# A change to a kernel

A Trainium2 kernel in raw Bass. Each change is traced through the code before it is run; then its result is given, and at the end why.

## The inputs

From the reference program:

~~~python
kernel_name = 'mk_gps_d2_gnn_r8_309ef2'
~~~

The reference program's inputs, by name, type and shape:

~~~text
x: float32 [1250, 1024]
src: int32 [20000]
dst: int32 [20000]
edge_type_2: int32 [20000]
L0_gnn_W: float32 [1024, 1024]
L0_gnn_b: float32 [1024]
L0_mix_W_qkv: float32 [1024, 3072]
L0_mix_gamma: float32 [1024]
L0_mix_beta: float32 [1024]
L0_mix_W_out: float32 [1024, 1024]
L0_mix_b_out: float32 [1024]
L0_ffn_w_gate: int32 [384, 1024]
L0_ffn_w_up: int32 [384, 1024]
L0_ffn_w_down: int32 [1024, 384]
L1_gnn_ln_weight: float32 [1024]
L1_gnn_W_rel: float32 [2, 1024, 286]
L1_gnn_W_root: float32 [1024, 286]
L1_gnn_conv_bias: float32 [286]
L1_gnn_wo_weight: float32 [286, 1024]
L1_mix_w_qkv: float32 [3072, 1024]
L1_mix_w_out: float32 [1024, 1024]
L1_mix_b_out: float32 [1024]
L1_ffn_Wg: float32 [1024, 8]
L1_ffn_W1: float32 [8, 1024, 256]
L1_ffn_b1: float32 [8, 256]
L1_ffn_W2: float32 [8, 256, 1024]
L1_ffn_b2: float32 [8, 1024]
~~~

## The kernel

This version passes the check below. Parts that the changes do not touch are left out, as marked.

~~~python
from contextlib import ExitStack
import numpy as np
import concourse.bass as bass
from concourse import mybir
F32 = mybir.dt.float32
F16 = mybir.dt.float16
I16 = mybir.dt.int16
I32 = mybir.dt.int32
U32 = mybir.dt.uint32
ALU = mybir.AluOpType
ACT = mybir.ActivationFunctionType
AX = mybir.AxisListType
NODES, DIM, EDGES = 1250, 1024, 20000
TN, NT = 128, 10
NP = TN * NT
LAST = NODES - TN * (NT - 1)
KD = DIM // 128
HEADS, DH = 16, 64
PAIRS = HEADS // 2
# ... lines 20 to 29 left out
EP, ET = 125, EDGES // 125
ST = 256
NB = NT * NREL
HN, HP = NODES // 2, NP // 2
NBK = 2 * NB
NST = 118
BW = HN + 1
GK = 8
LAG = 2
OUTS_AT = [5 * u // 2 + 1 for u in range(4 * NT)]
assert NST * ST >= EDGES + NBK * (ST - 1) - ST + 1 and NST % 2 == 0 and NBK % GK == 0
XS, WS, QS, VS, OS0 = 2.0**10, 2.0**8, 2.0**3, 2.0**6, 2.0**6
PS = QS * QS * DH**0.5
# ... lines 43 to 52 left out
    at, out = 0, {}
# ... lines 54 to 66 left out
    def link(self, ins):
        ins.then_inc(self.sem, 1)
        self.local += 1
        self.eng.wait_ge(self.sem, self.value())
# ... lines 71 to 78 left out
def build_program(nc, A, out):
    with ExitStack() as ctx:
# ... lines 81 to 94 left out
        def sb(name, shape, dt):
            return ctx.enter_context(nc.sbuf_tensor(name, shape, dt))
        def sem(name):
            return ctx.enter_context(nc.semaphore(name))
        SCR, S1 = 40960, 10240
# ... lines 100 to 105 left out
        R0, R2, R1 = part(0, SCR + 10240), part(SCR + 10240, 40960), part(SCR + 51200, 40960)
        WR = region("WR", 12288 + 4 * 6144)
        SR = region("SR", S1 + 29000)
        XTh, XTl = R0(0, F16, KD, NP), R0(20480, F16, KD, NP)
        OT0h, OT0l = R2(0, F16, KD, NP), R2(20480, F16, KD, NP)
        X = R1(0, F32, NT, DIM, parts=TN)
        O0 = X
        O1 = R2(0, F32, NT, DIM, parts=TN)
        wst, wsti = WR(0, F32, 3072), WR(0, I32, 3072)
        wh = [WR(12288 + 12288 * s, F16, 3072) for s in range(2)]
        wl = [WR(12288 + 12288 * s + 6144, F16, 3072) for s in range(2)]
        z = [SR(5120 * s, F32, NP, parts=TN) for s in range(2)]
        bcast = [R0(SCR + 4096 * s, F32, DIM, parts=TN) for s in range(2)]
# ... lines 119 to 126 left out
        ei = SR(S1 + 18432, I32, 3, ET, parts=EP)
        blki = SR(S1 + 18432 + 1920 + 1920, I32, ET, parts=EP)
        srcf, keyf, blkf, posf = (SR(S1 + 18432 + 1920 + 640 * j, F32, ET, parts=EP) for j in range(4))
        rec = SR(S1 + 22912, F32, ET, 2, parts=EP)
        pos = SR(S1 + 24192, U32, ET, parts=EP)
        minus = SR(S1 + 24832, F32, NST * ST * 2 // 128)
# ... lines 133 to 139 stand in the diff
        st_id, st_col = SR(S1 + 27776, F32, 1, parts=EP), SR(S1 + 27780, I32, 1, parts=EP)
        Bc = R0(0, I16, NB, NP, parts=TN)
        es = SR(S1, F32, NST // 2, 4, 2)
# ... lines 143 to 147 left out
        bias_g = SR(S1 + 21496, F32, DIM, parts=TN)
# ... lines 149 to 151 left out
        G0 = R2(0, F16, 2, NT, DIM, parts=TN)
        bias_o = WR(8192, F32, DIM, parts=TN)
        G0h, G0l = R2(0, F16, NT, DIM, parts=TN), R2(20480, F16, NT, DIM, parts=TN)
# ... lines 155 to 157 left out
        z1 = [SR(S1 + 5120, F32, DIM, parts=TN), SR(S1 + 20480, F32, DIM, parts=TN)]
# ... lines 159 to 190 left out
        iota_q, before, ones_h, iota_t, ids_h = (c16[:, 0:128], c16[:, 128:256], c16[:, 256:384], c16[:, 384:412],
                                                 c16[:, 412:432])
# ... lines 193 to 237 left out
        pt = ctx.enter_context(nc.psum_tensor("pt", [128, 2, 2, 512], F32))
# ... lines 239 to 249 left out
        w_loaded = sem("w_loaded")
        w_float = sem("w_float")
        w_split = sem("w_split")
        w_high = sem("w_high")
        w0_high = sem("w0_high")
        slot_begun = sem("slot_begun")
# ... lines 256 to 271 left out
        e_total = sem("e_total")
        e_sums = sem("e_sums")
        e_based = sem("e_based")
        e_mask, st_made, st_moved = sem("e_mask"), sem("st_made"), sem("st_moved")
        e_pos = sem("e_pos")
# ... lines 277 to 323 left out
        def load(eng, n, dst, src):
            if not isinstance(n, int) or n > 0:
                eng.wait_ge(w_split, n)
            eng.dma_start(dst, src).then_inc(w_loaded, 16)
# ... lines 328 to 355 left out
        def norm_stats(ch, i, tile, parts=None):
# ... lines 357 to 369 left out
        def turn_lows(dve, stage, i, s, hi, lo, scale):
            dve.wait_ge(turn_hi, i + (H0[stage] + 1))
            nc.vector.scalar_tensor_tensor(nodes_of(lo, i), turn_view(s), scale, nodes_of(hi, i),
                                           ALU.mult, ALU.subtract).then_inc(turn_lo, 1)
        def norm_dve(dve, ch, stage, hi, lo, scale, src=X):
# ... lines 375 to 379 left out
        def norm_one(act, stage, i, src=X, signal=None, to=z):
            act.wait_ge(st_ready, NORM0[stage] + i + 1)
            nc.scalar.activation(to[i % 2][:, 0:DIM], src[:, i], ACT.Identity, bias=nbias[:, i:i + 1],
                                 scale=rstd[:, i:i + 1]).then_inc(signal or z_ready, 1)
        def copy_one(act, stage, i, hi, scale):
            act.wait_ge(turn_done, TURN0[stage] + i + 1)
            nc.scalar.activation(nodes_of(hi, i), turn_view(i % 2), ACT.Copy, scale=scale).then_inc(turn_hi, 1)
        def norm_act(act, stage, hi, scale, src=X):
# ... lines 388 to 409 left out
        def gemm_nodes(pe, n, T, b, s, xh, xl, nk, width, chunks, kparts=None, tiles=range(NT)):
            pe.wait_ge(w_split, n + 1)
            kp = kparts or [128] * nk
            Wh, Wl = (w[s][:, 0:nk * width * chunks].rearrange("p (k n) -> p k n", k=nk) for w in (wh, wl))
            for i in tiles:
                for c in range(chunks):
# ... lines 416 to 421 left out
                    if t == 0:
                        x.then_inc(slot_begun, 1)
                    m.then_inc(mm_done, 1)
        def unit(pe, n, t, o, xh, xl, i):
            pe.wait_ge(w_split, n + 1)
# ... lines 427 to 429 left out
            if t % NT == 0:
                x.then_inc(slot_begun, 1)
# ... lines 432 to 438 left out
        def gemm_features(pe, T, b, Wh, Wl, xh, xl, begin=False):
            for c, (off, w) in enumerate(CH):
# ... lines 441 to 443 left out
                if begin and c == 0:
                    x.then_inc(slot_begun, 1)
# ... lines 446 to 462 left out
        def qk_tile(p):
            return TILE0["mix0"] + (p // 2 + 1) * NT + 6 * p + 6 * NT * max(p - 1, 0)
        def v0_pe_one(pe, d, T, i):
            n = SLOT0["mix0_qkv"] + 3 * d
            pe.wait_ge(w_split, n + 1)
            W = [w[n % 2][:, 0:2048].rearrange("p (k n) -> p k n", k=KD) for w in (wh, wl)]
# ... lines 469 to 472 left out
            if i == 0:
                a.then_inc(slot_begun, 1)
            b.then_inc(mm_done, 1)
        def v0_pe(pe, d, T):
            for i in range(NT):
                v0_pe_one(pe, d, T, i)
        def v0_act_one(act, d, T, i):
            act.wait_ge(mm_done, T + i + 1)
            nc.scalar.activation(Vst[d % 2][:, i, :, 0:DH],
                                 ps[0:TN, (T + i) % 4, 0:256].rearrange("p (h d) -> p h d", h=4), ACT.Copy,
                                 scale=VS / (XS * WS)).then_inc(hi_done, 1)
# ... lines 484 to 500 stand in the diff
                v0_act_one(act, d, T, i)
                if i == 1:
                    weights_high(act, 3 * d + 1)
        def v0_dve_one(dve, d, T, i):
            dve.wait_ge(hi_done, T + i + 1)
            nc.vector.scalar_tensor_tensor(
                Vst[d % 2][:, i, :, DH:128], ps[0:TN, (T + i) % 4, 0:256].rearrange("p (h d) -> p h d", h=4),
                VS / (XS * WS), Vst[d % 2][:, i, :, 0:DH], ALU.mult, ALU.subtract).then_inc(evac, 1)
# ... lines 509 to 517 stand in the diff
            for j in range(2):
                for c, (off, w) in enumerate(CH):
                    t = 3 * j + c
                    wait_ring(pe, T + t)
                    a, b = three(ps[:, (T + t) % 4, 0:w], [(W[0][:, k, j], W[1][:, k, j], XTh[:, k, off:off + w],
                                                            XTl[:, k, off:off + w]) for k in range(KD)])
# ... lines 524 to 529 stand in the diff
                    t = 3 * j + c
                    act.wait_ge(mm_done, T + (t + 1))
                    nc.scalar.activation(QK[p % 2][2 * j][:, off:off + w], ps[:, (T + t) % 4, 0:w], ACT.Copy,
                                         scale=QS / (XS * WS)).then_inc(hi_done, 1)
                    if t == 1:
                        weights_high(act, 3 * (p // 2) + 2 + p % 2)
        def qk0_dve_one(dve, p, T, t):
            j, c = divmod(t, 3)
            off, w = CH[c]
            dve.wait_ge(hi_done, T + (t + 1))
            nc.vector.scalar_tensor_tensor(QK[p % 2][2 * j + 1][:, off:off + w], ps[:, (T + t) % 4, 0:w],
                                           QS / (XS * WS), QK[p % 2][2 * j][:, off:off + w],
                                           ALU.mult, ALU.subtract).then_inc(evac, 1)
# ... lines 543 to 548 stand in the diff
        NGR = 3 * PAIRS
        def attn_tile(p):
            return TILE0["mix0"] + NT + 12 + 66 * p + NT * ((p + 1) // 2) if p < PAIRS - 1 else TILE0["gnn0"] - 60
        UNITS = [(c, kb) for c in range(3) for kb in range(NT)]
        NU = len(UNITS)
        FOLD_AT = (6, 18, 27)
        def score_bank(T, j):
            first = T % 4 // 2
            slot = (first, 2, 1 - first)[j % 3]
            return pt[:, 1] if slot == 2 else ps[:, 2 * slot:2 * slot + 2]
        def attn_pe(pe, p, T, s):
# ... lines 560 to 618 left out
        def attn_act(act, p, T, s):
# ... lines 620 to 632 left out
            if p == PAIRS - 1:
# ... lines 634 to 636 left out
        def acc_act(act, g):
# ... lines 638 to 641 left out
            nc.scalar.activation(oth[g // 3 % 2][:, off:off + w], pt[:, 0, g % 2, 0:w], ACT.Copy,
                                 scale=1.0 / (PS * VS)).then_inc(acc_hi, 1)
        def acc_dve(dve, g):
            off, w = CH[g % 3]
            dve.wait_ge(acc_hi, g + 1)
            nc.vector.scalar_tensor_tensor(otl[g // 3 % 2][:, off:off + w], pt[:, 0, g % 2, 0:w], 1.0 / (PS * VS),
                                           oth[g // 3 % 2][:, off:off + w], ALU.mult, ALU.subtract).then_inc(acc_out, 1)
        def fold_act(act, g):
            act.wait_ge(fold_done, g + 1)
            p, at = g // 3, tiles_of(g % 3)
# ... lines 652 to 658 stand in the diff
                nc.vector.scalar_tensor_tensor(Pl[u][0:r, :, 0:w], score_bank(T, j)[0:r, :, 0:w], 0.0, Ph[u][0:r, :, 0:w],
# ... lines 660 to 667 stand in the diff
            T = TILE0["mix0"] + NT + 6
            for p in range(PAIRS):
                if p + 1 < PAIRS:
                    if p % 2 == 1:
                        values(eng, (p + 1) // 2, T)
                        T += NT
                    heads(eng, p + 1, T)
                    T += 6
                attn(eng, p, T, p % 2)
                T += 6 * NT
        def pairs1(eng, first, second, chain=None, per=0):
            T0 = TILE0["mix1"]
            first(0, T0, T0, 0)
            with eng.Fori(0, PAIRS // 2 - 1) as j:
# ... lines 682 to 687 left out
            if chain:
                chain.leave(PAIRS // 2 - 1)
            p = PAIRS - 2
# ... lines 691 to 708 left out
        def _(pe):
            pe.wait_ge(const_ready, 1)
            T0 = TILE0["mix0"]
            for i in range(NT + LAG):
# ... lines 713 to 716 left out
                    turn8(i % 2)
                if i >= LAG:
# ... lines 719 to 732 stand in the diff
                    g_unit(pe, u)
                pe.wait_ge(z_ready, Z0["lnO"] + i + 1)
# ... lines 735 to 739 left out
            for st in range(NST):
                s, b = st // 2 % 3, st % 3
                if st >= 3:
                    pe.wait_ge(rows_out, st - 2)
                for q in range(2):
                    pe.wait_ge(oh_ready, st * 2 + q + 1)
                    at = st % 2 * 2 + q
# ... lines 747 to 750 left out
                if st in OUTS_AT:
                    u = OUTS_AT.index(st)
# ... lines 753 to 781 left out
            def ffn_up(u, h):
# ... lines 783 to 785 left out
                pe.wait_ge(w_split, n + 1)
# ... lines 787 to 791 left out
                if h == 0 and (i, c) in ((0, 0), (1, 1), (2, 0)):
                    x.then_inc(slot_begun, 1)
# ... lines 794 to 865 left out
            def qkv1(p, T, b, s):
                pe.wait_ge(w_split, p + (SLOT0["mix1_qkv"] + 1))
# ... lines 868 to 1027 left out
        def _(act):
            T0 = TILE0["mix0"]
            def first_high(n):
                act.wait_ge(w_loaded, 16 * n + 16)
                nc.scalar.activation(wh[n][:, 0:2048], wst[:, 0:2048], ACT.Copy, scale=WS).then_inc(w0_high, 1)
# ... lines 1033 to 1049 left out
            def g_high(u):
# ... lines 1051 to 1053 left out
                nc.scalar.activation(gstage[u % 4][:, 0], gtmp[u % 2], ACT.Copy, scale=GS).then_inc(g_hi, 1)
            for i in range(2):
                norm(i)
            weights_high(act, 13)
            for i in range(NT):
# ... lines 1059 to 1061 left out
                nc.scalar.activation(nodes_of(OT0h, i), turn_view(i % 2), ACT.Copy, scale=OS0).then_inc(turn_hi, 1)
                if i + 2 < NT:
                    norm(i + 2)
                if i in (2, 5, 7):
                    weights_high(act, 14 + i // 3)
            act.wait_ge(mm_done, TILE0["mix0_out"])
            nc.scalar.activation(Bc[:, 0:NT].rearrange("p a b -> p (a b)").bitcast(F32),
                                 kvs[:, 0, 0:1].to_broadcast([128, NT * NP // 2]), ACT.Copy).then_inc(bc_clear, 1)
            for r in range(4):
                act.wait_ge(g_saved[r], 16 * NT)
            for st in range(NST):
                act.wait_ge(oh_used, st * 2 + 2)
                if st >= 4:
# ... lines 1075 to 1081 stand in the diff
                    i = j * 2 + s
                    act.wait_ge(t_ready, i + 1)
                    act.wait_ge(mm_done, i * 2 + (T0 - 2))
                    nc.scalar.activation(ATh[s], t32, ACT.Copy).then_inc(at_hi, 1)
# ... lines 1086 to 1091 left out
            for u in range(9):
# ... lines 1093 to 1097 left out
                nc.scalar.activation(sg[u % 2][:, 0:w], ps[:, T % 4, 0:w], ACT.Silu,
                                     scale=1.0 / (127.0 * XS)).then_inc(sg_ready, 1)
# ... lines 1100 to 1115 left out
            for r in range(NREL):
                for i in range(NT):
# ... lines 1118 to 1122 left out
                    nc.scalar.activation(Hh[r][:, i, 0:FF], ps[0:TN, T % 4, 0:FF], ACT.Copy,
                                         scale=rn[:, 1, i:i + 1]).then_inc(h_hi, 1)
            def counts_high(q, r):
                act.wait_ge(c_loaded[r], q * 16 + 16)
                act.wait_ge(mm_done, q * 4 + (TILE0["gnn1"] + 3 * NT + 2 * r - 2))
                nc.scalar.activation(Bh[r], Bi[r], ACT.Copy).then_inc(c_hi, 1)
# ... lines 1129 to 1139 left out
            for i in range(NT):
                act.wait_ge(turn_done, r0 + i + 1)
                nc.scalar.activation(yTh[:, :, i * TN:(i + 1) * TN], turn_view(i % 2, 3), ACT.Copy,
                                     scale=YS).then_inc(turn_hi, 1)
            def soft(T, b, E, s, view):
# ... lines 1145 to 1148 left out
                nc.scalar.activation(view(er[e]), view(ps[:, b % 4, :]), ACT.Relu,
                                     scale=1.0 / (XS * WS)).then_inc(e_relu, 1)
# ... lines 1151 to 1157 left out
            def copy3(i):
# ... lines 1159 to 1161 left out
                nc.scalar.activation(XM[i % 3][0].rearrange("p (b k) n -> p b k n", b=2), turn_view(i % 2), ACT.Copy,
                                     scale=XS).then_inc(turn_hi, 1)
            for i in range(NT):
# ... lines 1165 to 1171 left out
                nc.scalar.activation(xr[i % 2][:, 0], z[i % 2][:, 0:DIM], ACT.Copy, scale=XS).then_inc(xr_hi, 1)
# ... lines 1173 to 1176 left out
            def rows_hi(t):
# ... lines 1178 to 1180 left out
                nc.scalar.activation(xT[t % 2][:, 0], pth[t % 2][:, 0], ACT.Copy).then_inc(xt_hi, 1)
            def up_hi(t):
# ... lines 1183 to 1185 left out
                nc.scalar.activation(hr[t % 2][:, 0], ps[:, 0, 0:HE], ACT.Relu, scale=1.0 / (XS * WS)).then_inc(u_hi, 1)
            def hidden_hi(t):
# ... lines 1188 to 1190 left out
                nc.scalar.activation(hT[t % 2][:, 0], psh16[:, 0:256].rearrange("p (k n) -> p k n", k=2),
                                     ACT.Copy).then_inc(ht_hi, 1)
            def y_first(t):
# ... lines 1194 to 1196 left out
                nc.scalar.activation(yo[t % 3][:, 0:512], ps[:, 2, :], ACT.Copy,
                                     scale=sc[:, t:t + 1]).then_inc(y_out[0], 1)
# ... lines 1199 to 1212 left out
        def _(pool):
# ... lines 1214 to 1238 left out
            def split_begin(n, width, scale):
                if not isinstance(n, int) or n >= 2:
                    pool.wait_ge(slot_begun, n)
                if scale == 1.0:
                    pool.wait_ge(w_float, n - SLOT0["ffn_up"] + 1)
                else:
                    pool.wait_ge(w_loaded, 16 * n + 16)
# ... lines 1246 to 1254 left out
            def split_low(s, width):
                g.tensor_tensor(wl[s][:, 0:width], wst[:, 0:width], wh[s][:, 0:width], ALU.subtract).then_inc(w_split, 1)
            def split(n, s, width, scale=WS):
# ... lines 1258 to 1260 left out
                if scale != 1.0:
                    split_scale(width)
                split_high(s, width)
                split_low(s, width)
# ... lines 1265 to 1273 left out
            def add_bias(n, bias):
                pool.wait_ge(b_loaded, 16 * n)
                for i in range(NT):
                    g.tensor_tensor(X[:, i], X[:, i], bias, ALU.add).then_inc(x_biased, 1)
            for i in range(NT):
                norm_scale(pool, ch, "ln0", i)
            def piece(p):
                s = p % 2
                pool.wait_ge(pw_loaded[s], 16 * (p // 2) + 16)
                ch.link(g.tensor_tensor(pst[s], pst[s], units[:, 2:3].to_broadcast([128, PIECE]), ALU.mult))
                if p >= 2:
# ... lines 1285 to 1295 stand in the diff
                if n == 4:
                    pool.wait_ge(e_pos, 1)
                    pool.wait_ge(e_clear, 16)
                for t in range(max(n - 4, 0) * ET // 8, max(n - 3, 0) * ET // 8):
                    g.indirect_dma_start(edges_d, bass.IndirectOffsetOnAxis(pos[:, t:t + 1], 0),
                                         rec[:, t, :], None).then_inc(e_moved, 16)
# ... lines 1302 to 1308 stand in the diff
            def scale(i):
                norm_scale(pool, ch, "lnO", i)
            def gain(i):
                v = z[i % 2][:, 0:DIM]
                pool.wait_ge(z_normed, i + 1)
                g.tensor_tensor(v, v, bcast[0], ALU.mult).then_inc(z_gained, 1)
            scale(0)
            scale(1)
            gain(0)
            pool.wait_ge(fold_out, NGR)
# ... lines 1319 to 1330 stand in the diff
            pool.wait_ge(deg_ready, 1)
            g.tensor_tensor(deg[:, 0], deg[:, 0], halves[:, :], ALU.pow).then_inc(dis_ready, 1)
            for i in range(NT):
                pool.wait_ge(at_hi, i + 1)
                g.tensor_tensor(ATl[i % 2], t32, ATh[i % 2], ALU.subtract).then_inc(at_lo, 1)
# ... lines 1336 to 1338 left out
                g.tensor_tensor(X[:, i], X[:, i], bias_o, ALU.add).then_inc(x_biased, 1)
# ... lines 1340 to 1344 left out
                if i == 4:
                    split_low(0, 2048)
# ... lines 1347 to 1349 left out
                if i == 7:
                    split_low(1, 2048)
            norm_scale(pool, ch, "ln1", NT - 1)
            split(22, 0, 2048, scale=1.0)
            split(23, 1, 3072, scale=1.0)
            def residual(i):
                pool.wait_ge(z_ready, Z0["ln2"] + i + 1)
                g.tensor_tensor(X[:, i], X[:, i], z[i % 2][:, 0:DIM], ALU.add).then_inc(zx_added, 1)
# ... lines 1358 to 1412 left out
        def _(sp):
            def x_rows(i):
                return A["x"][i * TN:i * TN + rows_of(i)]
            for i in range(NT):
                if i == NT - 1:
                    sp.wait_ge(const_ready, 1)
                sp.dma_start(X[0:rows_of(i), i], x_rows(i)).then_inc(xr_loaded[i], 16)
                if i == 1:
                    load(sp, 0, wst[:, 0:2048], A["w_mix0"][0])
            for j, n in enumerate(("src", "dst", "edge_type_2")):
                sp.dma_start(ei[:, j], A[n].rearrange("(p t) -> p t", p=EP)).then_inc(e_loaded, 16)
# ... lines 1424 to 1441 left out
            def load_scale():
                sp.wait_ge(p_used, 60 * (PAIRS - 1))
                for j, n in enumerate(("L0_mix_gamma", "L0_mix_beta")):
                    sp.dma_start(bcast[j], A[n].unsqueeze(0).to_broadcast([TN, DIM])).then_inc(b_loaded, 16)
# ... lines 1446 to 1471 left out
            sp.wait_ge(e_moved, 16 * ET)
            sp.dma_start(bias_g, A["L0_gnn_b"].unsqueeze(0).to_broadcast([TN, DIM])).then_inc(gb_loaded, 16)
            sp.wait_ge(b_loaded, 32)
            sp.dma_start(bias_o, A["L0_mix_b_out"].unsqueeze(0).to_broadcast([TN, DIM])).then_inc(b_loaded, 16)
# ... lines 1476 to 1478 left out
            for i in range(NT):
# ... lines 1480 to 1488 left out
                sp.dma_start(X[0:rows_of(i), i], x_rows(i)).then_inc(xr_loaded[i], 16)
# ... lines 1490 to 1508 left out
            sp.wait_ge(w_split, SLOT0["gnn1_out"])
            sp.dma_start(wst, A["w_gnn1_out"]).then_inc(w_loaded, 16)
# ... lines 1511 to 1522 left out
            sp.dma_start(bcast[1], A["L1_mix_b_out"].unsqueeze(0).to_broadcast([TN, DIM])).then_inc(b_loaded, 16)
# ... lines 1524 to 1537 left out
            for i in range(NT):
                sp.wait_ge(evac, TILE0["mix1_out"] + 3 * NT + i + 1)
                sp.dma_start(out[i * TN:i * TN + rows_of(i)], X[0:rows_of(i), i]).then_inc(stored, 16)
# ... lines 1541 to 1554 left out
        def _(dve):
            v = nc.vector
            ch = Chain(dve, dve_chain)
            def stt(o, a, scalar, b, op0, op1):
                return v.scalar_tensor_tensor(o, a, scalar, b, op0, op1)
            ch.link(v.memset(tick[:, :], 0.0))
            T0 = TILE0["mix0"]
            def stat(i):
                dve.wait_ge(xr_loaded[i], 16)
                norm_stats(ch, i, X[:, i])
            def edge_keys():
# ... lines 1566 to 1571 left out
                ch.link(stt(keyf, blkf, float(NREL), keyf, ALU.mult, ALU.add))
                ch.link(v.tensor_scalar(posf, rec[:, :, 1], float(HN), None, ALU.is_ge))
                ch.link(stt(keyf, keyf, 2.0, posf, ALU.mult, ALU.add))
                ch.link(stt(rec[:, :, 1], posf, -float(HN), rec[:, :, 1], ALU.mult, ALU.add))
                ch.link(stt(rec[:, :, 0], blkf, -float(TN), srcf, ALU.mult, ALU.add))
            def first_low(n):
                dve.wait_ge(w0_high, n + 1)
                stt(wl[n][:, 0:2048], wst[:, 0:2048], WS, wh[n][:, 0:2048], ALU.mult, ALU.subtract).then_inc(w_split, 1)
# ... lines 1580 to 1582 left out
            def mark(c):
                v.tensor_tensor(mask[:, c], keyf.unsqueeze(1).to_broadcast([EP, GK, ET]),
                                key_ids[:, c * GK:(c + 1) * GK].unsqueeze(2).to_broadcast([EP, GK, ET]), ALU.is_equal
                                ).then_inc(e_mask, 1)
            def count(c):
                dve.wait_ge(e_mask, c + 1)
# ... lines 1589 to 1601 stand in the diff
                    if i + 3 < NT:
                        stat(i + 3)
                if i == NT - 2:
# ... lines 1605 to 1612 left out
            for c in range(1, 4):
                mark(c)
            qk0_dve_one(dve, 0, T0, 1)
# ... lines 1616 to 1621 stand in the diff
            qk0_dve_one(dve, 0, T0, 4)
            count(3)
            qk0_dve_one(dve, 0, T0, 5)
            count(4)
            groups = [small[:, j].rearrange("p (a b) -> p a b", b=GK) for j in range(2)]
            ch.link(v.tensor_copy(groups[1], cum[:, :, :, ET - 1]))
            ch.link(v.tensor_copy(groups[0][:, :, 0:1], groups[1][:, :, 0:1]))
            v.tensor_tensor(groups[0][:, :, 1:GK], groups[1][:, :, 1:GK], groups[1][:, :, 0:GK - 1],
                            ALU.subtract).then_inc(e_total, 1)
            def edge_bases():
                dve.wait_ge(e_sums, 1)
                ch.link(v.tensor_scalar(smalli, pt[0:EP, 0, 1, 0:NBK], float(ST - 1), None, ALU.add))
                ch.link(v.tensor_scalar(smalli, smalli, ST.bit_length() - 1, None, ALU.logical_shift_right))
                ch.link(v.tensor_copy(small[:, 2], smalli))
                ch.link(v.tensor_tensor_scan(small[:, 3], small[:, 2], small[:, 2], 0.0, ALU.add, ALU.max))
                ch.link(v.tensor_tensor(small[:, 4], small[:, 3], small[:, 2], ALU.subtract))
                ch.link(stt(small[:, 5], small[:, 4], float(ST), pt[0:EP, 0, 0, 0:NBK], ALU.mult, ALU.add))
                ch.link(v.tensor_tensor(small[:, 6], small[:, 5], small[:, 1], ALU.subtract))
                ch.link(v.tensor_tensor(small[:, 7], small[:, 6], small[:, 0], ALU.add))
                v.tensor_scalar(small[:, 8], small[:, 7], -1.0, None, ALU.add).then_inc(e_based, 1)
                dve.wait_ge(e_based, 1)
            def supertiles():
                ch.link(v.tensor_tensor(small[:, 9], small[:, 3], st_id.to_broadcast([EP, NBK]), ALU.is_le))
# ... lines 1645 to 1672 stand in the diff
                T, cols = T0 + u, slice(u // NT * 256, u // NT * 256 + 256)
                dve.wait_ge(mm_done, T + 1)
                if u >= 2:
                    dve.wait_ge(g_ready, u - 1)
                stt(gtmp[u % 2], ps[0:TN, T % 4, 0:256], 1.0 / (XS * WS), bias_g[:, cols],
                    ALU.mult, ALU.add).then_inc(evac, 1)
            def g_low(u):
                dve.wait_ge(evac, T0 + u + 1)
                dve.wait_ge(g_hi, u + 1)
                stt(gstage[u % 4][:, 1], gtmp[u % 2], GS, gstage[u % 4][:, 0], ALU.mult,
                    ALU.subtract).then_inc(g_ready, 1)
# ... lines 1684 to 1687 left out
            def hot(j):
                s = j % 3
                if j >= 3:
                    dve.wait_ge(oh_used, 4 * j - 8)
                v.tensor_tensor(ohs[s], iota_n[:, 0:TN].unsqueeze(1).to_broadcast([128, 4, TN]),
                                es[:, j, :, 0].unsqueeze(2).to_broadcast([128, 4, TN]), ALU.is_equal)
                for q in range(4):
                    v.tensor_scalar(ohd[s][:, q, 0:HN], iota_n[:, 0:HN], es[:, j, q, 1:2], None,
                                    ALU.is_equal).then_inc(oh_ready, 1)
            for i in range(NT):
# ... lines 1698 to 1703 stand in the diff
                        g_low(u - 1)
                if i + 2 < NT:
                    norm_stats(ch, i + 2, O0[:, i + 2], statsO)
                g_low(4 * i + 3)
                turn_lows(dve, "lnO", i, i % 2, OT0h, OT0l, OS0)
                if i == NT - 4:
# ... lines 1710 to 1712 left out
                    hot(0)
# ... lines 1714 to 1716 left out
            def add_rows(st):
                off = dve.value_load(st_offi[0:1, st:st + 1], min_val=0, max_val=(NBK - 1) * HP)
                dve.wait_ge(rows_out, st + 1)
                if st >= 1:
# ... lines 1721 to 1731 stand in the diff
                if st % 2 == 0 and st // 2 + 2 < NST // 2:
                    hot(st // 2 + 2)
                if st in OUTS_AT:
                    u = OUTS_AT.index(st)
                    if u < NT:
                        dve.wait_ge(xr_loaded[u], 32)
                    dve.wait_ge(mm_done, TILE0["mix0_out"] + u + 1)
                    x = X[:, u % NT, u // NT * 256:u // NT * 256 + 256]
# ... lines 1740 to 1746 stand in the diff
            v.tensor_scalar(deg[:, 0], deg[:, 1], 1.0, None, ALU.add).then_inc(deg_ready, 1)
            for s in range(2):
                ch.link(v.memset(z[s][:, NODES:NP], 0.0))
# ... lines 1750 to 1755 left out
            def make(i):
# ... lines 1757 to 1768 left out
                stt(d, ident[0:TN, 0:TN], deg[:, 1, i:i + 1], d, ALU.mult, ALU.add).then_inc(t_ready, 1)
            def put(i, c):
                T, x = T0 + 2 * i + c, X[:, i, c * 512:(c + 1) * 512]
                dve.wait_ge(mm_done, T + 1)
                dve.wait_ge(x_biased, i + 1)
                stt(x, ps[0:TN, T % 4, :], deg[:, 2, i:i + 1], x, ALU.mult, ALU.add).then_inc(evac, 1)
# ... lines 1775 to 1777 left out
            def to_float(n, width):
                dve.wait_ge(w_loaded, 16 * (n + 1))
                v.tensor_copy(wst[:, 0:width], wsti[:, 0:width]).then_inc(w_float, 1)
# ... lines 1781 to 1811 left out
            for u in range(9):
# ... lines 1813 to 1826 left out
                v.tensor_tensor(HTl[:, UP[u][0], off:off + w], h, hh, ALU.subtract).then_inc(h_done, 1)
# ... lines 1828 to 1842 left out
            v.tensor_scalar(ssq[:, :], ssq[:, :], 1.0 / DIM, 1e-6, ALU.mult, ALU.add).then_inc(ms_ready, 1)
# ... lines 1844 to 1851 left out
            v.tensor_scalar(rn[:, 1], ssq[:, :], HS / (XS * WS), None, ALU.mult).then_inc(rn_ready, 1)
# ... lines 1853 to 1859 left out
            for r in range(NREL):
                for i in range(NT):
                    T = T0 + (r + 1) * NT + i
                    dve.wait_ge(h_hi, r * NT + i + 1)
                    stt(Hl[r][:, i, 0:FF], ps[0:TN, T % 4, 0:FF], rn[:, 1, i:i + 1], Hh[r][:, i, 0:FF],
                        ALU.mult, ALU.subtract).then_inc(evac, 1)
            dve.wait_ge(evac, T0 + 3 * NT)
            v.engine_nop().then_inc(h_done, 2 * NT)
            def low(u, r):
                dve.wait_ge(c_hi, u + 1)
                v.tensor_tensor(Bl[r], Bi[r], Bh[r], ALU.subtract).then_inc(c_lo, 1)
            def mean_add(q, r, c0):
                for l in range(2):
# ... lines 1873 to 1880 left out
                    stt(yy, o[:, 0:FF], dens[:, 1:2], yy, ALU.mult, ALU.add).then_inc(evac, 1)
            def elu(q):
# ... lines 1883 to 1887 left out
                stt(yy, ye, -1.0, yy, ALU.add, ALU.add).then_inc(y_done, 1)
# ... lines 1889 to 1905 left out
            for i in range(NT + 2):
                if i < NT:
                    dve.wait_ge(turn_hi, H0["gnn1"] + i + 1)
                    at = slice(i * TN, (i + 1) * TN)
                    stt(yTl[:, :, at], turn_view(i % 2, 3), YS, yTh[:, :, at], ALU.mult,
                        ALU.subtract).then_inc(turn_lo, 1)
# ... lines 1912 to 1982 left out
            stt(b2s[32:32 + NE], b2r[32:32 + NE], BS, b2s[32:32 + NE], ALU.mult,
                ALU.subtract).then_inc(b2_split, 1)
            dve.wait_ge(gate_w, 48)
            ch.link(v.tensor_scalar(wg_h, wg_f, WS, None, ALU.mult))
            stt(wg_l, wg_f, WS, wg_h, ALU.mult, ALU.subtract).then_inc(gate_split, 1)
            def row_low(i):
                dve.wait_ge(xr_hi, i + 1)
                stt(xr[i % 2][:, 1], z[i % 2][:, 0:DIM], XS, xr[i % 2][:, 0], ALU.mult, ALU.subtract).then_inc(xr_ready, 1)
            def low3(i):
                dve.wait_ge(turn_hi, i + (H0["ln3"] + 1))
                hi, lo = (a.rearrange("p (b k) n -> p b k n", b=2) for a in XM[i % 3])
                stt(lo, turn_view(i % 2), XS, hi, ALU.mult, ALU.subtract).then_inc(turn_lo, 1)
# ... lines 1995 to 2021 left out
            v.tensor_tensor(gs[1], gs[0], wide(g1[0]), ALU.subtract).then_inc(g_mask, 1)
# ... lines 2023 to 2099 left out
            v.tensor_scalar(pick_e[:, 1], exp_f, row_e, WS / BS, ALU.is_equal, ALU.mult).then_inc(blk_ready, 1)
# ... lines 2101 to 2104 left out
            v.tensor_scalar(sc, sc_s, 1.0 / (SS * WS), None, ALU.mult).then_inc(sc_ready, 1)
# ... lines 2106 to 2110 left out
            def up_lo(t):
                dve.wait_ge(u_hi, t + 1)
                ch.link(v.tensor_scalar(hm[t % 2], ps[:, 0, 0:HE], 1.0 / (XS * WS), 0.0, ALU.mult, ALU.max))
                v.tensor_tensor(hr[t % 2][:, 1], hm[t % 2], hr[t % 2][:, 0], ALU.subtract).then_inc(u_lo, 1)
# ... lines 2115 to 2139 left out
def lay_out(inputs):
# ... lines 2141 to 2150 left out
    heads = kp(inputs["L0_mix_W_qkv"]).reshape(128, KD, 3, DIM)
# ... lines 2152 to 2198 left out
~~~

## The check

Each version is built for the chip and then run in the instruction-level simulator with its race detector on. The run must end, and the outputs must be finite and agree with the reference within bounds. A version can fail by a data race, a semaphore race, a deadlock, NaN or inf, wrong values, a read of memory that it has not written, or a refusal by the build. The simulator fills memory that was never written with NaN and refuses most reads of bytes that still belong to an earlier tile.

## Change 1, to the kernel above

~~~diff
--- before.py
+++ after.py
@@ -133,7 +133,8 @@
         stripes = R1(0, F16, NT, 2 * DIM, parts=EP)[:, :, 2 * DIM - GK * ET:2 * DIM]
         mask, cum = (stripes[:, half].rearrange("p c (b t) -> p c b t", t=ET)
                      for half in (slice(0, NBK // GK), slice(NT // 2, NT // 2 + NBK // GK)))
-        spot = [SR(5120 * j, F32, GK, ET, parts=EP) for j in range(2)]
+        spot = R1(0, F32, NT, DIM, parts=EP)[:, 0:GK, TN:TN + ET]
+        spots = SR(S1 + 18432, F32, NBK // GK, ET, parts=EP)
         ones, lower = SR(S1 + 26752, F32, 128), SR(S1 + 27264, F32, 128)
         small, key_ids = R2(10496, F32, 12, NBK, parts=EP), R2(12416, F32, NBK, parts=EP)
         smalli = R2(12576, I32, NBK, parts=EP)
@@ -484,17 +485,12 @@
         def weights_high(act, n):
             act.wait_ge(slot_begun, n)
             act.wait_ge(w_loaded, 16 * n + 16)
-            w = wst[:, 0:2048]
-            nc.scalar.activation(wh[n % 2][:, 0:2048], w, ACT.Copy, scale=WS).then_inc(w_high, 1)
-            act.wait_ge(w_high, 2 * n - 3)
-            nc.scalar.activation(w, w, ACT.Copy, scale=WS).then_inc(w_high, 1)
-        def high_only(act, n):
-            act.wait_ge(slot_begun, n)
-            act.wait_ge(w_loaded, 16 * n + 16)
             nc.scalar.activation(wh[n % 2][:, 0:2048], wst[:, 0:2048], ACT.Copy, scale=WS).then_inc(w_high, 1)
+        def weights_low(dve, n):
+            dve.wait_ge(w_high, n - 1)
+            nc.vector.scalar_tensor_tensor(wl[n % 2][:, 0:2048], wst[:, 0:2048], WS, wh[n % 2][:, 0:2048], ALU.mult,
+                                           ALU.subtract).then_inc(w_split, 1)
         def v0_act(act, d, T):
-            if d == 1:
-                act.wait_ge(e_pos, 1)
             if d >= 2:
                 act.wait_ge(p_used, (d - 1) * 120)
             for i in range(NT):
@@ -509,9 +505,11 @@
         def v0_dve(dve, d, T, beside=None):
             for i in range(NT):
                 v0_dve_one(dve, d, T, i)
+                if i == 2:
+                    weights_low(dve, 3 * d + 1)
                 if beside and d == 1:
                     beside(i)
-        def qk0_pe(pe, p, T):
+        def qk0_pe(pe, p, T, beside=None):
             n = SLOT0["mix0_qkv"] + 3 * (p // 2) + 1 + p % 2
             pe.wait_ge(w_split, n + 1)
             W = [w[n % 2][:, 0:2048].rearrange("p (k j n) -> p k j n", k=KD, j=2) for w in (wh, wl)]
@@ -524,6 +522,8 @@
                     if t == 0:
                         a.then_inc(slot_begun, 1)
                     b.then_inc(mm_done, 1)
+                    if beside and t == 2:
+                        beside()
         def qk0_act(act, p, T):
             for j in range(2):
                 for c, (off, w) in enumerate(CH):
@@ -543,6 +543,8 @@
         def qk0_dve(dve, p, T, beside=None):
             for t in range(6):
                 qk0_dve_one(dve, p, T, t)
+                if t == 2:
+                    weights_low(dve, 3 * (p // 2) + 2 + p % 2)
                 if beside:
                     beside(t)
         HEAD = (slice(0, DH), slice(DH, 2 * DH))
@@ -652,7 +654,7 @@
             nc.scalar.activation(O0[:, at[0]:at[-1] + 1, p * 128:(p + 1) * 128],
                                  pt[0:TN, 0, g % 2, 0:128 * len(at)].rearrange("p (a d) -> p a d", d=128),
                                  ACT.Copy).then_inc(fold_out, 1)
-        def attn_dve(dve, p, T, s, beside=None):
+        def attn_dve(dve, p, T, s):
             for j, (c, kb) in enumerate(UNITS):
                 w, r, u = CH[c][1], rows_of(kb), (p * NU + j) % 6
                 dve.wait_ge(hi_done, T + 2 * j + 2)
@@ -660,8 +662,6 @@
                                                ALU.max, ALU.subtract).then_inc(evac, 2)
                 if kb == 4 and 3 * p + c >= 1:
                     acc_dve(dve, 3 * p + c - 1)
-                if beside and j % 3 == 2:
-                    beside(j // 3)
             if p == PAIRS - 1:
                 acc_dve(dve, NGR - 1)
         def mix0(eng, values, heads, attn):
@@ -719,14 +719,14 @@
                     pe.wait_ge(turn_lo, i - LAG + 1)
                     v0_pe_one(pe, 0, T0, i - LAG)
             qk0_pe(pe, 0, T0 + NT)
-            def attend0(pe, p, T, s):
-                if p == 0:
-                    pe.wait_ge(e_total, 1)
-                    nc.tensor.matmul(pt[0:EP, 0, 0, 0:NBK], lower[0:EP, 0:EP], small[:, 0, :], start=True, stop=True)
-                    nc.tensor.matmul(pt[0:EP, 0, 1, 0:NBK], ones[0:EP, 0:EP], small[:, 0, :], start=True,
-                                     stop=True).then_inc(e_sums, 1)
-                attn_pe(pe, p, T, s)
-            mix0(pe, v0_pe, qk0_pe, attend0)
+            def edge_sums():
+                pe.wait_ge(e_total, 1)
+                nc.tensor.matmul(pt[0:EP, 0, 0, 0:NBK], lower[0:EP, 0:EP], small[:, 0, :], start=True, stop=True)
+                nc.tensor.matmul(pt[0:EP, 0, 1, 0:NBK], ones[0:EP, 0:EP], small[:, 0, :], start=True,
+                                 stop=True).then_inc(e_sums, 1)
+            def heads(pe, p, T):
+                qk0_pe(pe, p, T, edge_sums if p == 1 else None)
+            mix0(pe, v0_pe, heads, attn_pe)
             r0 = TURN0["lnO"]
             for i in range(NT):
                 for u in range(max(2, 4 * i), 4 * i + 4):
@@ -1075,7 +1075,7 @@
                     act.wait_ge(b_free, st - 3)
                 nc.scalar.activation(rw[st % 4], pb[st % 3][0:TN, 0:BW], ACT.Copy).then_inc(rows_out, 1)
                 if st - 1 in (OUTS_AT[0], OUTS_AT[NT], OUTS_AT[2 * NT]):
-                    high_only(act, 17 + OUTS_AT.index(st - 1) // NT)
+                    weights_high(act, 17 + OUTS_AT.index(st - 1) // NT)
             T0, r0 = TILE0["agg0"], TURN0["agg0"]
             with act.Fori(0, NT // 2) as j:
                 for s in range(2):
@@ -1285,11 +1285,7 @@
                     pool.wait_ge(pw_saved[s], 32 * (p // 2))
                 ch.link(g.tensor_tensor(psh[s], pst[s], units[:, 3:4].to_broadcast([128, PIECE]), ALU.mult))
                 g.tensor_tensor(psl[s], pst[s], psh[s], ALU.subtract).then_inc(pw_split, 1)
-            def low_part(n):
-                pool.wait_ge(w_high, 2 * n - 2)
-                split_low(n % 2, 2048)
             for n in range(2, 12):
-                low_part(n)
                 if n == 2:
                     for k in pieces_of(1):
                         piece(k)
@@ -1302,7 +1298,6 @@
                 if n in AFTER_SLOT:
                     for k in pieces_of(AFTER_SLOT[n]):
                         piece(k)
-            low_part(12)
             for k in pieces_of(PAIRS - 1):
                 piece(k)
             pool.wait_ge(b_loaded, 32)
@@ -1319,12 +1314,9 @@
             g.iota(iota_n, pattern=[[1, BW]], base=0, channel_multiplier=0,
                    allow_small_or_imprecise_dtypes=True).then_inc(iota_ready, 1)
             gain(1)
-            low_part(13)
             for i in range(2, NT):
                 scale(i)
                 gain(i)
-                if i in (4, 7, 9):
-                    low_part(13 + i // 3)
             pool.wait_ge(mm_done, TILE0["mix0_out"])
             pool.wait_ge(z_ready, Z0["lnO"] + NT)
             g.memset(Bc[:, NT:NB].rearrange("p a b -> p (a b)").bitcast(F32), 0.0).then_inc(bc_clear, 1)
@@ -1589,13 +1581,12 @@
                 group = mask[:, c].rearrange("p b t -> p (b t)")
                 ch.link(v.tensor_tensor_scan(cum[:, c].rearrange("p b t -> p (b t)"),
                                              group, group, 0.0, ALU.add, ALU.max))
-            def spot_of(b):
-                c, at = divmod(b, GK)
-                m = stt(spot[min(c, 1)][:, at], cum[:, c, at], small[:, 8, b:b + 1], mask[:, c, at], ALU.add, ALU.mult)
-                if at == GK - 1:
-                    ch.link(m)
-                    if c > 0:
-                        ch.link(v.tensor_tensor(spot[0], spot[0], spot[1], ALU.add))
+            def spots_of(c):
+                for at in range(GK):
+                    b = c * GK + at
+                    m = stt(spot[:, at], cum[:, c, at], small[:, 8, b:b + 1], mask[:, c, at], ALU.add, ALU.mult)
+                ch.link(m)
+                ch.link(v.tensor_reduce(spots[:, c], spot.rearrange("p b t -> p t b"), AX.X, ALU.add))
             for i in range(NT + LAG):
                 if i < NT:
                     turn_lows(dve, "ln0", i, i % 2, XTh, XTl, XS)
@@ -1616,6 +1607,7 @@
             mark(4)
             count(0)
             qk0_dve_one(dve, 0, T0, 2)
+            weights_low(dve, 2)
             count(1)
             qk0_dve_one(dve, 0, T0, 3)
             count(2)
@@ -1645,28 +1637,30 @@
                 ch.link(v.tensor_reduce(small[:, 10, 0:1], small[:, 9], AX.X, ALU.add))
                 ch.link(v.tensor_scalar(small[:, 11, 0:1], small[:, 10, 0:1], float(NBK - 1), float(HP), ALU.min, ALU.mult))
                 v.tensor_copy(st_col, small[:, 11, 0:1]).then_inc(st_made, 1)
-            def place_edges(q):
-                for b in range(4 * q, 4 * q + 4):
-                    spot_of(b)
-                if q == NU // 3 - 1:
-                    ch.link(v.tensor_reduce(posf, spot[0].rearrange("p b t -> p t b"), AX.X, ALU.add))
+            def place_first(t):
+                if t == 3:
+                    edge_bases()
+                if t == 4:
+                    spots_of(0)
+            def place_more(i):
+                if i in (0, 3, 5, 7):
+                    spots_of((i + 2) // 2 if i else 1)
+            def place_last(t):
+                if t == 0:
+                    ch.link(v.tensor_reduce(posf, spots.rearrange("p c t -> p t c"), AX.X, ALU.add))
                     v.tensor_copy(pos, posf).then_inc(e_pos, 1)
-            def find_supertiles(i):
-                if i == 3:
+                if t == 1:
                     supertiles()
             def halves_first(t):
                 dve.wait_ge(fold_out, 3 * PAIRS // 2)
                 for i in range(2 * t, min(2 * t + 2, NT)):
                     half_stats(ch, i, O0[:, i], statsO)
             def heads(dve, p, T):
-                qk0_dve(dve, p, T, halves_first if p == PAIRS - 2 else None)
+                qk0_dve(dve, p, T, place_first if p == 1 else place_last if p == 2 else
+                        halves_first if p == PAIRS - 2 else None)
             def values(dve, d, T):
-                v0_dve(dve, d, T, find_supertiles)
-            def attend0(dve, p, T, s):
-                if p == 0:
-                    edge_bases()
-                attn_dve(dve, p, T, s, place_edges if p == 0 else None)
-            mix0(dve, values, heads, attend0)
+                v0_dve(dve, d, T, place_more)
+            mix0(dve, values, heads, attn_dve)
             dve.wait_ge(fold_out, NGR)
             T0 = TILE0["gnn0"]
             def g_sum(u):
@@ -1698,6 +1692,8 @@
                 dve.wait_ge(z_gained, i + 1)
                 zz = z[i % 2][:, 0:DIM]
                 v.tensor_tensor(zz, zz, bcast[1], ALU.add).then_inc(z_ready, 1)
+                if i in (0, 3, 6, 8):
+                    weights_low(dve, 13 + (i + 1) // 3)
                 for u in range(4 * i, 4 * i + 4):
                     g_sum(u)
                     if u > 4 * i:
@@ -1721,11 +1717,6 @@
                     dve.wait_ge(b_free, st)
                 rows = flat[:, bass.ds(off, BW)]
                 v.tensor_tensor(rows, rows, rw[st % 4], ALU.add).then_inc(b_free, 1)
-            def low_of(n):
-                dve.wait_ge(w_high, 30 + n - 16)
-                stt(wl[n % 2][:, 0:2048], wst[:, 0:2048], WS, wh[n % 2][:, 0:2048], ALU.mult,
-                    ALU.subtract).then_inc(w_split, 1)
-            hot(1)
             dve.wait_ge(bc_clear, 2)
             dve.wait_ge(st_moved, 16)
             for st in range(NST):
@@ -1740,7 +1731,7 @@
                     stt(x, out_bank(u), 1.0 / (OS0 * WS), x, ALU.mult, ALU.add).then_inc(evac, 1)
                 add_rows(st)
                 if st - 3 in (OUTS_AT[0], OUTS_AT[NT], OUTS_AT[2 * NT]):
-                    low_of(17 + OUTS_AT.index(st - 3) // NT)
+                    weights_low(dve, 17 + OUTS_AT.index(st - 3) // NT)
             dve.wait_ge(b_free, NST)
             ends = flat.rearrange("p (i q c) -> p i q c", q=2 * NREL, c=HP)[:, :, :, HN]
             ch.link(v.tensor_reduce(deg[:, 1], ends, AX.X, ALU.add))
~~~

### Trace

1. The diff, in order.
 - `spot` moves from `SR(5120*j)` to R1 columns `TN:TN+ET`; a new `spots` sits at `SR(S1 + 18432)`.
 - `weights_high` loses its second activation, so w_high rises by 1 per slot. `high_only` goes, `weights_low` is new on DVE, and `v0_act` loses its e_pos wait.
 - `v0_dve`, `qk0_dve`, `qk0_pe` gain `weights_low` or `beside` calls; `attn_dve` loses its own.
 - PE's edge sums into pt[:,0,0:2] move into heads p=1.
 - Pool loses every `low_part`.
 - `spots_of` replaces `spot_of`, and the place_* callbacks are redistributed.
 - The lnO loop gains `weights_low(13..16)`.
 - After `add_rows`, `low_of` goes, and so does the line `hot(1)`.

2. w_high counts. Slots 0 and 1 use w0_high, so n = 2 is the first w_high increment and `dve.wait_ge(w_high, n - 1)` asks for 1. At n = 17 it asks for 16, which is slots 2..17 counted once each. The calls run p=0: 2; p=1: 3; d=1: 4; p=2: 5; up to p=7: 12; then 13..19. Both engines issue them in ascending order.

3. Does a `weights_low` wait block its own producer? For d=1, ACT calls `weights_high(4)` after i=1, needing slot_begun 4 from PE's first v0 tile; DVE asks after i=2. For p, ACT converts after t=1 and DVE asks after t=2. In lnO, ACT converts 13 before the loop and 14, 15, 16 at i = 2, 5, 7; DVE asks at i = 0, 3, 6, 8. PE's u=10 (i=2) needs w_split 14, given at i=0; u=20 (i=5) needs 15, given at i=3; u=30 (i=7) needs 16, given at i=6. No cycle appears. The low formula now scales wst by WS itself, matching the removed in-place scaling. wst is reloaded behind w_split, after the low part has read it.

4. `spot`. EDGES/125 gives ET = 160, so it covers R1 float columns 128..287, rows 0..7. The stripes start at half column 2048-1280 = 768, float column 384, so they do not meet. `fold_act` writes columns p*128..p*128+127: p=0 ends at 127, and p=1 is the first overlap. The last `spots_of(4)` is in values d=1 at i=7, before DVE's attn p=1, whose evac increments precede the fold of p=1. The chain link on the reduce closes that.

5. `spots`. 5 × 160 × 4 = 3200 bytes, S1+18432..21632 (mark(4) and `count(4)` give five groups of 8). It covers ei, srcf and keyf; posf starts at 22272. The last reader of keyf is `mark(4)`, whose e_mask is waited in `count(4)`, well before. bias_g overlaps the last 136 bytes but loads after e_moved. Each slice c = 0..4 is written (p=1 t=4; then i = 0, 3, 5, 7 giving 1, 2, 3, 4) before place_last reduces them.

6. Edge sums. PE waits e_total after t=2 of heads p=1; DVE raised it before mix0. DVE's `edge_bases` comes after t=3, whose matmul is issued after the sums. The attention accumulators take pt[:,0] only after DVE evacuates p=0 scores, later on DVE than `edge_bases`. Ordered.

7. e_pos and Pool. Pool waits e_pos at n=4 and DVE gives it at heads p=2 t=0. DVE no longer needs Pool for w_split before that. The dropped e_pos wait in `v0_act` fits spot leaving the SR(0) area, though the line placing Vst is left out. The SP lines for pieces and for st_made are left out too, so their order cannot be checked.

8. `hot(1)`: is j=1 made anywhere else? The printed calls are `hot(0)` in the `i == NT - 4` branch and, in the supertile loop, `if st % 2 == 0 and st // 2 + 2 < NST // 2: hot(st // 2 + 2)`. At st=0 that is j=2, at st=2 j=3, and so on to j=58 at st=112. The only j=1 call was the removed line. The unprinted lines are unchanged, and a second `hot(1)` there would have given the passing version four increments too many and a duplicate. So j=1 is never made.

9. Effect on PE. It waits `oh_ready, st * 2 + q + 1`. Each `hot` adds 4. The passing version made 59 × 4 = 236, exactly the last wait (117*2+1+1 = 236). Now there are 58 × 4 = 232. Early trips: hot(0) gives 4, and hot(2) at st=0 brings 8, needing no oh_used. At st=2 (s = 2//2%3 = 1) PE's wait of 5 is met by hot(2), and PE reads ohs[1]/ohd[1], which no `hot` has filled: one-hots of stale bytes. Whether those bytes were written under an earlier view is in left-out lines.

10. Middle and last trips. hot(4) at DVE st=4 waits oh_used 8, reached with PE's st=3 done, so the loop keeps moving. hot(j) waits 4j-8 and PE stays within the count until st=115, whose last wait is 232. At st=116 PE waits for 233 with 232 the final value. ACT then waits `oh_used, st * 2 + 2` = 234. DVE's `add_rows(116)` waits `rows_out` 117, and no further `hot` exists because st=116 would give j=60, outside 59. PE, ACT and DVE stand still.

11. Weighing. The weight split, spot move and edge reordering hold on the printed lines. The missing j=1 one-hot first gives a read of stale operands at st=2, whose detection depends on what those bytes hold; the shortage of four oh_ready increments is certain on every schedule and no output is finished before it. The forecast is a hang at supertile 116, with a refused read of unwritten bytes as the second possibility.

Verdict before the run: it deadlocks (chance of passing: 4 in 100).

### Result

The version produced NaN or inf.

~~~text
NonfiniteError: SR has 1048 nan elements, 1.59912109375%
~~~

## Trying a fix

Steps 8 and 9 found this: the removed `hot(1)` leaves `ohs[1]`/`ohd[1]` stale at st=2. The message's SR total, 1048 / 0.0159912109375 = 65536 = 128 × 512, suits a 512-column matmul operand there, likely `ohd[1]`. The repair restores that call before the supertile loop.

~~~diff
--- before.py
+++ after.py
@@ -1718,4 +1718,5 @@
                 rows = flat[:, bass.ds(off, BW)]
                 v.tensor_tensor(rows, rows, rw[st % 4], ALU.add).then_inc(b_free, 1)
+            hot(1)
             dve.wait_ge(bc_clear, 2)
             dve.wait_ge(st_moved, 16)
~~~

With `hot(1)` back, slot 1 holds its one-hots before PE reads it at st=2, and `oh_ready` reaches 59 × 4 = 236, the last wait. The call has no `oh_used` wait and stands where the passing version had it. The remaining risk is a fault after st=2 that the early stop hid; the `w_high` waits of 16, 17 and 18 for slots 17 to 19 match single increments, so a pass is likely. Chance of passing: 93 in 100.

The patched version passed the check.

The run confirms that the missing `hot(1)` was the only fault that the check meets in this version; the patched version was not run on a chip. The patch cures the fault: it restores one deleted line and leaves the weight split, the `spot` move and the edge reordering in place. That the counted elements belong to `ohd[1]` rests on left-out lines, and the pass does not settle it.

## Why change 1 failed

The deciding rule comes from the code: a count on `oh_ready` says how many writes were made, not which slot holds them. Before the change `hot(0)`, `hot(1)` and `hot(2)` came in the order in which PE takes the slots, so each count also named its slot. The fault does not depend on the simulator: by the printed waits supertiles 2 and 3 would use stale one-hots on a chip too.

The trace in hindsight. Step 9 reached the cause: "PE reads ohs[1]/ohd[1], which no `hot` has filled". Step 11 then ranked the `oh_ready` shortage above it as "certain on every schedule", although the stale read is equally certain: the increments of `hot(0)` and `hot(2)` meet PE's waits at st = 2 on any schedule.

The read also comes at st = 2, the hang only at st = 116. The check stopped at non-finite values on the way, so a finishing output was not needed. The printed views `z` and `spots` show SR holding F32 data earlier, so leftover bytes with some NaN patterns deserved weighing before the hang. The simulator fills unwritten memory with NaN, and only 1.6 percent of the counted elements were NaN, so most of that operand had been written. Which earlier data the stale slot lies over rests on left-out lines.

The counts in steps 8 to 10 hold. The hang they predict was not reached, since the run ended first; the patched version does not have it, because `hot(1)` supplies the missing four.

To carry over. When a change removes one call from a rotation of buffers guarded by a counting semaphore, check which slot each wait's count was raised for: a later slot's increments can pass the wait and release a read of the unfilled one long before the shortfall stalls the loop.
